# A change to a kernel

A Trainium2 kernel in raw Bass. Each change is traced through the code before it is run; then its result is given, and at the end why.

## The inputs

From the reference program:

~~~python
kernel_name = 'mk_prb_d1_jaxref_r8_58ccf2'
_drawn_inputs = setup_inputs
def setup_inputs(seed: int=0):
    np.random.seed(seed)
    _w = jnp.asarray
    def _L0_attn_setup():
        import jax, jax.numpy as jnp
        import numpy as np
        B, S, D = (2, 256, 256)
        N_HEADS, N_KV_HEADS = (16, 4)
        HEAD_DIM = D // N_HEADS
        def _apply_rope(xh, positions):
            Dh = xh.shape[-1]
            half = Dh // 2
            freqs = 1.0 / 10000.0 ** (jnp.arange(half, dtype=jnp.float32) / half)
            angles = positions[:, None].astype(jnp.float32) * freqs[None, :]
            cos, sin = (jnp.cos(angles), jnp.sin(angles))
            xp = xh.reshape(*xh.shape[:-1], half, 2)
            x0, x1 = (xp[..., 0], xp[..., 1])
            r0 = x0 * cos - x1 * sin
            r1 = x0 * sin + x1 * cos
            return jnp.stack([r0, r1], axis=-1).reshape(xh.shape)
        key = jax.random.key(seed)
        ks = jax.random.split(key, 5)
        x = jax.random.normal(ks[0], (B, S, D), dtype=jnp.float32)
        W_q = jax.random.normal(ks[1], (D, D), dtype=jnp.float32) * 0.02
        W_k = jax.random.normal(ks[2], (D, N_KV_HEADS * HEAD_DIM), dtype=jnp.float32) * 0.02
        W_v = jax.random.normal(ks[3], (D, N_KV_HEADS * HEAD_DIM), dtype=jnp.float32) * 0.02
        W_o = jax.random.normal(ks[4], (D, D), dtype=jnp.float32) * 0.02
        return {'x': x, 'W_q': W_q, 'W_k': W_k, 'W_v': W_v, 'W_o': W_o}
    _L0_attn_in = _L0_attn_setup()
    def _L0_ffn_setup():
        import jax, jax.numpy as jnp
        import numpy as np
        NUM_EXPERTS = 8
        TOP_K = 2
        HIDDEN = 256
        INTER = 256
        SWIGLU_LIMIT = 7.0
        BATCH, SEQ = (4, 256)
        key = jax.random.key(seed)
        k0, k1, k2, k3, k4 = jax.random.split(key, 5)
        x = jax.random.normal(k0, (BATCH, SEQ, HIDDEN), jnp.float32)
        Wr = jax.random.normal(k1, (HIDDEN, NUM_EXPERTS), jnp.float32) * 0.02
        Wg = jax.random.normal(k2, (NUM_EXPERTS, HIDDEN, INTER), jnp.float32) * 0.02
        Wu = jax.random.normal(k3, (NUM_EXPERTS, HIDDEN, INTER), jnp.float32) * 0.02
        Wd = jax.random.normal(k4, (NUM_EXPERTS, INTER, HIDDEN), jnp.float32) * 0.02
        return {'hidden_states': x, 'Wr': Wr, 'Wg': Wg, 'Wu': Wu, 'Wd': Wd}
    _L0_ffn_in = _L0_ffn_setup()
    _d = {'L0_attn_x': _L0_attn_in['x'], 'L0_attn_W_q': _L0_attn_in['W_q'], 'L0_attn_W_k': _L0_attn_in['W_k'], 'L0_attn_W_v': _L0_attn_in['W_v'], 'L0_attn_W_o': _L0_attn_in['W_o'], 'L0_ffn_Wr': _L0_ffn_in['Wr'], 'L0_ffn_Wg': _L0_ffn_in['Wg'], 'L0_ffn_Wu': _L0_ffn_in['Wu'], 'L0_ffn_Wd': _L0_ffn_in['Wd']}
    _x0 = _d['L0_attn_x']
    _d['L0_attn_x'] = jax.random.normal(jax.random.fold_in(jax.random.key(seed), 1), (2, 1024, 256), dtype=_x0.dtype)
    del _x0
    return _d
def setup_inputs(seed=0):
    import zlib
    import numpy as np
    out = dict(_drawn_inputs(seed))
    spreads = {}
    factors = {'L0_attn_W_q': 8.0,
     'L0_attn_W_k': 8.0,
     'L0_attn_W_v': 8.0,
     'L0_attn_W_o': 8.0,
     'L0_ffn_Wr': 5.458,
     'L0_ffn_Wg': 4.736,
     'L0_ffn_Wu': 4.683,
     'L0_ffn_Wd': 4.686}
    for name, (base, spread) in spreads.items():
        noise = np.random.default_rng([zlib.crc32(name.encode()), seed]).standard_normal(out[name].shape)
        drawn = base * np.exp(spread * noise) if base else spread * noise
        out[name] = jnp.asarray(drawn.astype(out[name].dtype))
    for name, factor in factors.items():
        out[name] = (out[name] * factor).astype(out[name].dtype)
    return out
~~~

## The kernel

This version passes the check below. Parts that the changes do not touch are left out, as marked.

~~~python
import math
from contextlib import ExitStack
import numpy as np
import concourse.bass as bass
from concourse import mybir
F32 = mybir.dt.float32
F32R = mybir.dt.float32r
BF16 = mybir.dt.bfloat16
I32 = mybir.dt.int32
U32 = mybir.dt.uint32
ALU = mybir.AluOpType
ACT = mybir.ActivationFunctionType
X_AXIS = mybir.AxisListType.X
P = 128
HD = 16
LN_EPS = 1e-5
CLAMP = 7.0
FAR = 3.0e38
def build(nc, x, w_q, w_k, w_v, w_o, w_r, w_g, w_u, w_d, cos_t, sin_t, out):
    B, S, D = x.shape
    C = D // P
    NH = w_q.shape[1] // HD
    KV = w_k.shape[1] // HD
    R = NH // KV
    E, _, F = w_g.shape
    NT = B * S // P
    ST_T = S // P
    G = B * KV
    HALF = S // 2
    KT = S // P
    QT = HALF // P
# ... lines 32 to 50 stand in the diff
        def sb(name, shape, dt=F32):
            return ctx.enter_context(nc.sbuf_tensor(name, shape, dt))
        def sem(name):
            return ctx.enter_context(nc.semaphore(name))
# ... lines 55 to 57 left out
        KC = KV // 2
        attn_t = big[:, 0:KC * B * S].rearrange("p (c t) -> p c t", c=KC)
        probs = [big[:, KC * B * S + i * R * HALF:KC * B * S + (i + 1) * R * HALF]
                 .rearrange("p (r q) -> p r q", r=R) for i in range(2)]
        xs = sb("xs", [P, NT, D])
        xn = sb("xn", [P, NT, D])
        xn_t = [sb(f"xn_t{k}", [P, C, HALF]) for k in range(2 * B)]
        wqk = sb("wqk", [P, C, (NH + KV) * HD])
        wvr = sb("wvr", [P, C, KV * HD + E])
# ... lines 67 to 76 stand in the diff
        std = [sb(f"std{h}", [P, TB]) for h in range(2)]
        rstd = [sb(f"rstd{h}", [P, TB]) for h in range(2)]
        neg_shift = [sb(f"neg_shift{h}", [P, TB]) for h in range(2)]
        eps = sb("eps", [P, 1])
        v_all = sb("v_all", [P, NT, KV * HD])
        ident = sb("ident", [P, P])
        earlier = sb("earlier", [P, P])
# ... lines 84 to 116 left out
        rows = [in_spare(i, D) for i in range(4)]
# ... lines 118 to 125 left out
        qs = [sb(f"qs{i}", [P, 2, HALF], F32R) for i in range(4)]
        ka = [sb(f"ka{p}", [P, 2, HALF], F32R) for p in range(2)]
        kb = [sb(f"kb{p}", [P, 2, HALF], F32R) for p in range(2)]
        ms = [sb(f"ms{p}", [P, 2, HALF], F32R) for p in range(2)]
        ones_r = sb("ones_r", [P, P], F32R)
        v_st = [sb(f"v_st{p}", [P, KT, 32]) for p in range(2)]
        mx = [sb(f"mx{h}", [P, R * QT, 2]) for h in range(2)]
        neg_mx = sb("neg_mx", [P, R * QT])
# ... lines 134 to 141 stand in the diff
        hot_tile = spare.bitcast(BF16)[:, 2 * NT * P:2 * NT * (P + SLOTS)].rearrange("p (n w) -> p n w", w=SLOTS)
        y_got = [rope_a[0][:, k * D:(k + 1) * D] for k in range(2)]
        fin = [rope_a[1 + i // 2][:, i % 2 * D:(i % 2 + 1) * D] for i in range(4)]
        bank = [ctx.enter_context(nc.psum_tensor(f"bank{i}", [P, 1024], F32)) for i in range(4)]
# ... lines 146 to 149 left out
        pj_ps = [[half_bank(i) for i in ((4, 5, 6) if k % 2 else (0, 1, 3))] for k in range(2 * B)]
# ... lines 151 to 159 left out
        mx_ps = [half_bank(4), half_bank(5), half_bank(6)]
        o_ps = half_bank(7)
        wo_ps = mx_ps
# ... lines 163 to 170 left out
        stacks_padded = sem("stacks_padded")
# ... lines 172 to 185 left out
        rope_done = sem("rope_done")
# ... lines 187 to 209 left out
        act_t_ready = sem("act_t_ready")
        y_ready = sem("y_ready")
        y_copied = sem("y_copied")
# ... lines 213 to 225 stand in the diff
        exp_done = sem("exp_done")
        products_done = sem("products_done")
        o_free = sem("o_free")
# ... lines 229 to 237 left out
        BLOCKS = 2 * B
        PARTS = [(k, 2) for k in range(BLOCKS - 1)] + [(k, m) for k in range(BLOCKS) for m in range(2)] + [(BLOCKS - 1, 2)]
        NP = len(PARTS)
        VECTOR_COS = (3, 5, 7)
        AHEAD = 2
# ... lines 243 to 249 stand in the diff
            if k == BLOCKS - 1:
                return pj_ps[k][m]
            return xn_t[k][:, m, :] if m < 2 else rope_hi[k][:, 0:HALF].bitcast(F32)
        def stored_before(q):
            return sum(32 if PARTS[o][1] < 2 else 64 for o in range(q % 3, q, 3))
        SHARED = 15
        def shared_with(t):
            n = t - (SLOTS - SHARED)
            return list(range(4 * STEPS * n // SHARED, 4 * STEPS * (n + 1) // SHARED))
        def out_tiles(n):
            return (range(0, KT), range(KT, KT + QT), range(KT + QT, NT))[n]
        def first_use(k):
            return 4 * k + (k > 0)
# ... lines 263 to 275 stand in the diff
            for k in range(2 * B):
                sp.dma_start(xs[:, k * TB:(k + 1) * TB, :], xt[:, k * TB:(k + 1) * TB, :]).then_inc(x_loaded[k], 16)
            wo_rows = w_o.rearrange("(r c s d) n -> r s d c n", r=R, s=2, d=HD)
            with sp.Fori(0, E) as e:
                for c in range(C):
                    sp.dma_start(wgu[:, e, c, 0:F], w_g[e, c * P:(c + 1) * P, :]).then_inc(experts_loaded, 16)
                    sp.dma_start(wgu[:, e, c, F:2 * F], w_u[e, c * P:(c + 1) * P, :]).then_inc(experts_loaded, 16)
                    sp.dma_start(wdn[:, e, c, :], w_d[e, c * P:(c + 1) * P, :]).then_inc(experts_loaded, 16)
            for r in range(R):
                for s in range(2):
                    sp.dma_start(wo_s[32 * r + HD * s:32 * r + HD * (s + 1), :, :], wo_rows[r, s]).then_inc(wo_loaded, 16)
            def store_part(q):
                k, m = PARTS[q]
                n, done = q % 3, qk_stored[q % 3]
                b, cols = k // 2, slice(k % 2 * HALF, (k % 2 + 1) * HALF)
                sp.wait_ge(lo_ready, q + 1)
                if m < 2:
                    q_rows = q_hl[b, 8 * m:8 * m + 8, :, cols].rearrange("n (s d) q -> s n d q", s=2)
                    sp.dma_start(q_rows[0], rope_hi[n][:, 0:HALF].bitcast(F32)).then_inc(done, 16)
                    sp.dma_start(q_rows[1], rope_lo[n][:, 0:HALF].bitcast(F32)).then_inc(done, 16)
                else:
                    for j, half in enumerate((rope_hi, rope_hi, rope_lo, rope_lo)):
                        sp.dma_start(k_st[b, :, HD * j:HD * (j + 1), k % 2, :],
                                     half[n][0:KV * HD, :].bitcast(F32)).then_inc(done, 16)
            def store_y(t, i):
                sp.wait_ge(y_copied, t + 1)
                sp.dma_start(rows_out[bass.ts(t, P), :], y_s[i]).then_inc(y_stored[i], 16)
            for q in range(NP):
# ... lines 304 to 306 left out
            for t in range(NP - 2, NP):
                store_y(t, t % 4)
            def load_q(g, h, i):
                b, kv = g // KV, g % KV
                src = q_hl[b].rearrange("(r k) d q -> k d r q", k=KV)[kv][:, :, h * HALF:(h + 1) * HALF]
                for s in range(2):
                    for j in range(2):
                        rows_from = STACK * s + 2 * HD * j
                        sp.dma_start(qs[i][rows_from:rows_from + 2 * HD, :, :].bitcast(F32),
# ... lines 316 to 328 stand in the diff
                        sp.dma_start(ms[i][row:row + 1, :, :].rearrange("o j (t c) -> o (j t) c", c=P).bitcast(F32),
                                     part[i][STEPS * s:STEPS * (s + 1), :].bitcast(F32)).then_inc(m_loaded[i], 16)
            for m in range(3):
                sp.wait_ge(qk_stored[m], stored_before(NP + m))
# ... lines 333 to 339 left out
            with sp.Fori(NP // 4, SLOTS // 4 - 2) as j:
                for i in range(4):
                    store_y(4 * j + i, i)
            for t in range(4 * (SLOTS // 4 - 2), SLOTS - 9):
# ... lines 344 to 350 stand in the diff
            def period(g, p, last):
                sp.wait_ge(st_ready, 2 * KT * 2 * g + 1)
                load_kb(g + 1, 1 - p)
                if not last:
                    sp.wait_ge(mx_scored, NI * (2 * g + 2) - 1)
# ... lines 356 to 362 stand in the diff
                        load_q(g + 2, h, 2 * p + h)
            with sp.Fori(0, G // 2 - 1) as j:
                for p in range(2):
                    period(2 * j + p, p, False)
            period(G - 2, 0, True)
            sp.wait_ge(mx_taken, taken(2 * G, 1))
            load_m(1)
            for t in range(NT):
                sp.wait_ge(fin_ready, t + 1)
                sp.dma_start(out_t[:, t, :], fin[t % 4]).then_inc(stored[t % 4], 16)
            for i in range(4):
                sp.wait_ge(stored[i], 16 * NT // 4)
        @block.gpsimd
        def _(pool):
# ... lines 377 to 398 left out
                pool.memset(v_st[p][:, :, HD + 1:], 0.0).then_inc(pool_made, 1)
                pool.memset(v_st[p][:, :, HD:HD + 1], 1.0).then_inc(pool_made, 1)
            pool.wait_ge(pool_made, 16)
# ... lines 402 to 409 stand in the diff
                    out=rows[t % 4], out_offset=None, in_=xn_d[:, :],
                    in_offset=bass.IndirectOffsetOnAxis(ap=token_of[:, t:t + 1], axis=0)).then_inc(rows_loaded[t % 4], 16)
            def times_cos(q):
                (k, m), n, rows_q = PARTS[q], q % 3, part_rows(q)
                if not vector_cos(q):
# ... lines 415 to 418 left out
                    pool.tensor_tensor(rope_a[n][0:rows_q, 0:HALF], projected(k, m)[0:rows_q, :],
                                       cos_s[0:rows_q, k % 2 * HALF:(k % 2 + 1) * HALF], ALU.mult).then_inc(cos_done, 1)
            def times_sin(q):
                (k, m), n, rows_q = PARTS[q], q % 3, part_rows(q)
                pool.wait_ge(swapped, q + 1)
                pool.tensor_tensor(rope_b[n][0:rows_q, :], rope_b[n][0:rows_q, :],
                                   sin_s[0:rows_q, k % 2 * HALF:(k % 2 + 1) * HALF], ALU.mult).then_inc(sin_done, 1)
# ... lines 426 to 432 left out
            pool.wait_ge(xn_stored, 16 * 2 * B)
# ... lines 434 to 438 left out
            for t in range(4, SLOTS):
# ... lines 440 to 442 left out
                if q < NP:
# ... lines 444 to 446 left out
            def stage_v(g, p):
                pool.tensor_copy(v_st[p][:, :, 0:HD],
                                 v_all[:, (g // KV) * ST_T:(g // KV + 1) * ST_T, (g % KV) * HD:(g % KV + 1) * HD]).then_inc(v_staged, 1)
            pool.wait_ge(vr_taken, 4 * B)
# ... lines 451 to 455 left out
            def mix_tile(t):
                for k in range(2):
                    pool.indirect_dma_start(
                        out=y_got[k][:, :], out_offset=None, in_=rows_out[:, :],
                        in_offset=bass.IndirectOffsetOnAxis(ap=place_i[:, k * NT + t:k * NT + t + 1], axis=0)
# ... lines 461 to 466 left out
                pool.tensor_tensor(y_got[0][:, :], y_got[0][:, :], y_got[1][:, :], ALU.add).then_inc(mix, 1)
                pool.wait_ge(mix, 4 * t + 3)
                pool.tensor_tensor(xs[:, t, :], xs[:, t, :], y_got[0][:, :], ALU.add).then_inc(mix, 1)
                pool.wait_ge(mix, 4 * t + 4)
            MIX_UNITS = 12
            for u in range(2 * G - 1):
# ... lines 473 to 481 left out
                if g % 2 and g < G - 1:
                    pool.wait_ge(attn_ready, g + h)
                    q0 = g // KV * S + h * HALF
                    pool.tensor_copy(attn_t[:, g % KV // 2, q0:q0 + HALF], o_t[h]).then_inc(o_t_free, 1)
                if h and g < G - 2:
# ... lines 487 to 489 left out
        def _(act):
            def by_chunk(w):
                return w.rearrange("(c p) n -> p c n", p=P)
            act.dma_start(wvr[:, :, 0:KV * HD], by_chunk(w_v)).then_inc(small_loaded, 16)
            act.dma_start(wvr[:, :, KV * HD:], by_chunk(w_r)).then_inc(small_loaded, 16)
# ... lines 495 to 498 left out
            def copy_columns(k):
                for c in range(C):
                    act.wait_ge(tr_ready, C * k + c + 1)
                    act.activation(xn_t[k][:, c, :], tr_ps[c], ACT.Copy).then_inc(xn_t_ready, 1)
# ... lines 503 to 506 left out
            for k in range(2 * B):
# ... lines 508 to 510 left out
                for j in range(TB // 2, TB):
                    last = act.activation(xn[:, k * TB + j, :], xs[:, k * TB + j, :], ACT.Identity,
                                          bias=neg_shift[k % 2][:, j:j + 1], scale=rstd[k % 2][:, j:j + 1])
# ... lines 514 to 516 left out
            copy_columns(2 * B - 1)
            act.wait_ge(diff_ready, 1)
            act.activation(gate_t[:, 1, :], gate_t[:, 0, :], ACT.Exp).then_inc(gate_exp, 1)
            for k in range(BLOCKS - 1):
                act.wait_ge(pj_ready, 3 * (k + 1))
                for m in range(3):
                    rows_m = (P, P, KV * HD)[m]
                    act.activation(projected(k, m)[0:rows_m, :], pj_ps[k][m][0:rows_m, :], ACT.Copy).then_inc(pj_copied, 1)
            act.wait_ge(hot_tile_ready, 1)
            act.activation(in_tile[:, :, 1, :], hot_tile, ACT.Copy, scale=partition_no[:, 0:1]).then_inc(in_tile_ready, 1)
            def high_part(q):
                n, rows_q = q % 3, part_rows(q)
                act.wait_ge(rope_done, q + 1)
                if q >= 3:
# ... lines 531 to 548 stand in the diff
                                   ACT.Copy).then_inc(rows_t_ready, 1)
                if not first:
# ... lines 551 to 557 stand in the diff
            for q in range(AHEAD - 1):
                high_part(q)
            for t in range(NP):
# ... lines 561 to 575 stand in the diff
                        act.wait_ge(products_done, s - 1)
                    for j in range(2):
# ... lines 578 to 590 stand in the diff
            for b in range(B):
                for h in range(2):
                    k = 2 * b + h
                    t0 = b * ST_T + h * TB
# ... lines 595 to 611 left out
                    for j in range(TB // 2):
                        last = nc.vector.tensor_scalar(xn[:, t0 + j, :], xs[:, t0 + j, :], mean_var[h][:, j, 0:1],
                                                       rstd[h][:, j:j + 1], ALU.subtract, ALU.mult)
                    last.then_inc(xn_ready, 1)
            for b in range(B):
                for h in range(2):
# ... lines 618 to 620 left out
                    vr = vr_ps[k][:, 0:TB * (KV * HD + E)].rearrange("p (t n) -> p t n", t=TB)
                    nc.vector.tensor_copy(v_all[:, t0:t0 + TB, :], vr[:, :, 0:KV * HD]).then_inc(vr_taken, 1)
                    nc.vector.tensor_copy(logits[:, t0:t0 + TB, :], vr[:, :, KV * HD:]).then_inc(vr_taken, 1)
# ... lines 624 to 629 left out
            dve.wait_ge(vr_taken, 4 * B)
            numbers = expert_no[:, 0:NT, :]
            def pick(lg, k):
                link(nc.vector.tensor_reduce(top[:, k, :], lg[:, :, :], X_AXIS, ALU.max))
                link(nc.vector.tensor_tensor(cand[:, :, :], lg[:, :, :],
                                             top[:, k, :].unsqueeze(2).to_broadcast([P, NT, E]), ALU.is_ge))
                link(nc.vector.scalar_tensor_tensor(cand[:, :, :], cand[:, :, :], -float(E), numbers,
                                                    ALU.mult, ALU.add))
                link(nc.vector.tensor_reduce(choice[:, k, :], cand[:, :, :], X_AXIS, ALU.min))
# ... lines 639 to 641 left out
            link(nc.vector.scalar_tensor_tensor(logits2[:, :, :], onehot[:, 0, :, :], -FAR, logits[:, :, :],
                                                ALU.mult, ALU.add))
            pick(logits2, 1)
            nc.vector.engine_nop().then_inc(choices_ready, 1)
            nc.vector.tensor_tensor(gate_t[:, 0, :], top[:, 1, :], top[:, 0, :], ALU.subtract).then_inc(diff_ready, 1)
# ... lines 647 to 649 left out
            src, step = 0, 1
            while step < 2 * NT:
                a, z = sums[src], sums[1 - src]
                nc.vector.tensor_copy(z[:, 0:step, :], a[:, 0:step, :])
                link(nc.vector.tensor_tensor(z[:, step:, :], a[:, step:, :], a[:, 0:2 * NT - step, :], ALU.add))
                src, step = 1 - src, 2 * step
            incl = sums[src]
            link(nc.vector.tensor_tensor(over[:, :, :], incl[:, 2 * NT - 1, :].unsqueeze(2).to_broadcast([P, E, NT]),
                                         limit[:, :, :], ALU.is_gt))
            link(nc.vector.reduce_sum(n_tiles[:, :], over[:, :, :], axis=X_AXIS))
            csrc, step = 1, 1
            while step < E:
                a, z = cum[csrc] if step > 1 else n_tiles, cum[1 - csrc]
                nc.vector.tensor_copy(z[:, 0:step], a[:, 0:step])
                link(nc.vector.tensor_tensor(z[:, step:], a[:, step:], a[:, 0:E - step], ALU.add))
                csrc, step = 1 - csrc, 2 * step
            ends = cum[csrc]
            link(nc.vector.tensor_tensor(n_tiles[:, :], ends[:, :], n_tiles[:, :], ALU.subtract))
            link(nc.vector.tensor_scalar(n_tiles[:, :], n_tiles[:, :], float(P), None, ALU.mult))
            link(nc.vector.tensor_tensor(totals[:, :, :].rearrange(flat), incl[:, :, :].rearrange(flat), total_ps, ALU.subtract))
            link(nc.vector.tensor_tensor(totals[:, :, :].rearrange(flat), totals[:, :, :].rearrange(flat),
                                         rank_ps, ALU.add))
            link(nc.vector.tensor_tensor(totals[:, :, :], totals[:, :, :],
                                         n_tiles[:, :].unsqueeze(1).to_broadcast([P, 2 * NT, E]), ALU.add))
            link(nc.vector.tensor_tensor(totals[:, :, :].rearrange(flat), totals[:, :, :].rearrange(flat),
                                         onehot[:, :, :, :].rearrange("p k t e -> p (k t e)"), ALU.mult))
            link(nc.vector.reduce_sum(place[:, :], totals[:, :, :], axis=X_AXIS))
# ... lines 677 to 681 left out
            dve.wait_ge(xn_stored, 16 * 2 * B)
            dve.wait_ge(tr_ready, C * 2 * B)
# ... lines 684 to 690 left out
                                        row_no[:, :].unsqueeze(1).to_broadcast([P, 8, P]), ALU.is_equal).then_inc(in_row_ready, 1)
            def rope_sum(q):
                if 1 <= q <= NP:
# ... lines 694 to 708 stand in the diff
                    dve.wait_ge(hi_ready, q - 1)
                    dve.wait_ge(rope_done, q - 1)
                    if q >= 5:
                        dve.wait_ge(qk_stored[n], stored_before(q - 2))
                    cols_q = part_cols(q - 2)
                    nc.vector.tensor_tensor(rope_lo[n][0:rows_q, 0:cols_q], rope_a[n][0:rows_q, 0:cols_q],
                                            rope_hi[n][0:rows_q, 0:cols_q].bitcast(F32), ALU.subtract).then_inc(lo_ready, 1)
                if q < NP:
                    (k, m), n, rows_q = PARTS[q], q % 3, part_rows(q)
# ... lines 718 to 721 left out
                    if q >= 3:
                        dve.wait_ge(rope_done, q - 2)
                    nc.vector.stream_shuffle(rope_b[n][0:rows_q, :], projected(k, m)[0:rows_q, :],
                                             [d ^ 1 for d in range(32)]).then_inc(swapped, 1)
                    if vector_cos(q):
                        dve.wait_ge(hi_ready, q - 2)
                        dve.wait_ge(lo_ready, q - 2)
                        nc.vector.tensor_tensor(rope_a[n][0:rows_q, 0:HALF], projected(k, m)[0:rows_q, :],
                                                cos_s[0:rows_q, k % 2 * HALF:(k % 2 + 1) * HALF], ALU.mult).then_inc(cos_done, 1)
# ... lines 731 to 733 left out
            link(nc.vector.reduce_sum(slot_e[:, :], slot_ge[:, :, :], axis=X_AXIS))
# ... lines 735 to 737 left out
            nc.vector.tensor_tensor(token_of[:, :], inverse_ps[:, SLOTS:], token_part[:, :], ALU.add).then_inc(tokens_ready, 1)
            dve.wait_ge(gate_exp, 1)
            link(nc.vector.tensor_scalar(gate_t[:, 2, :], gate_t[:, 1, :], 1.0, None, ALU.add))
            link(nc.vector.reciprocal(gate[:, 0, :], gate_t[:, 2, :]))
            nc.vector.tensor_tensor(gate[:, 1, :], gate_t[:, 1, :], gate[:, 0, :], ALU.mult).then_inc(gates_ready, 1)
# ... lines 743 to 761 stand in the diff
            def split_maxima(v, h, i, sent):
                dve.wait_ge(mx_scored, i)
                if sent is not None:
                    dve.wait_ge(m_loaded[h], sent)
                turned = mx_ps[TURN % 3][0:R * QT, 0:P]
                nc.vector.tensor_copy(m_hi[h][:, :], turned).then_inc(m_hi_ready, 1)
                dve.wait_ge(m_hi_ready, v + 1)
                nc.vector.tensor_tensor(m_lo[h][:, :], turned, m_hi[h][:, :].bitcast(F32), ALU.subtract).then_inc(mx_taken, 1)
            def first_max(n):
                v, k = n // (2 * STEPS), n // 2 % STEPS
                if n % 2 == 0:
                    take_a(v, v, k)
                else:
                    take_b(v, v, k)
                    if v and k == 0:
                        split_maxima(0, 0, scored(1, TURN), None)
                    if k == STEPS - 1:
                        join_maxima(v, v)
            def expert(t, i):
                dve.wait_ge(silu_ready, t + 1)
                nc.vector.tensor_scalar(act_g[i], act_g[i], CLAMP, -CLAMP, ALU.min, ALU.max).then_inc(clip_done, 1)
                dve.wait_ge(clip_done, t + 1)
                nc.vector.tensor_tensor(act_h[i], gu_ps[i][:, F:2 * F], act_g[i], ALU.mult).then_inc(act_ready, 1)
# ... lines 785 to 789 left out
            for t in range(NP):
                expert(t, t % 2)
# ... lines 792 to 795 left out
            with dve.Fori(NP // 4, (SLOTS - SHARED) // 4) as j:
                for i in range(4):
                    expert(4 * j + i, i % 2)
                    take_y(4 * j + i - 2, (i + 2) % 4, i % 2, 16 * (j - 1 if i < 2 else j))
            for t in range(SLOTS - SHARED, SLOTS):
                todo = shared_with(t)
                for n in todo[0:1]:
                    first_max(n)
                expert(t, t % 2)
# ... lines 805 to 809 left out
            def turn_output(u, first=False):
                dve.wait_ge(products_done, KT * (u + 1))
                if not first:
# ... lines 813 to 821 left out
            def group(g, p, first=False):
                for h in range(2):
                    u = 2 * g + h
                    begun = first and h == 0
                    for k in range(STEPS):
# ... lines 827 to 831 left out
                        if k == STEPS - 2 and p == h and not begun:
                            turn_back(g - 1 + h, 1 - h)
                        take_b(u + 2, h, k)
                        if k == 0:
                            split_maxima(u + 1, 1 - h, scored(u + 2, TURN), None if begun else 64 * (g + h))
                    turn_output(u, first and h == 0)
            for g in range(G - 1):
                group(g, g % 2, first=g == 0)
            u = 2 * G - 2
            join_maxima(u + 1, 1)
            invert_sums(u - 1)
            split_maxima(u + 1, 1, NI * (u + 2), 64 * (G - 1))
            def finish(n):
                for t in out_tiles(n):
# ... lines 846 to 848 left out
                    nc.vector.tensor_tensor(fin[t % 4], wo_ps[t % 3][:, 0:D], xs[:, t, :], ALU.add).then_inc(fin_ready, 1)
# ... lines 850 to 854 left out
            nc.vector.transpose(attn_t[:, KC - 1, (B - 1) * S:(B - 1) * S + HALF], o_n[0]).then_inc(attn_ready, 1)
# ... lines 856 to 862 left out
            nc.vector.transpose(attn_t[:, KC - 1, (B - 1) * S + HALF:B * S], o_n[1]).then_inc(attn_ready, 1)
            finish(2)
        @block.tensor
        def _(pe):
            mm = nc.tensor.matmul
# ... lines 868 to 879 left out
            for k in range(2 * B):
                if k < 2 * B - 1:
                    columns(k + 1)
                pe.wait_ge(xn_t_ready, C * (k + 1))
                for j in range(TB):
                    for c in range(C):
                        last = mm(vr_ps[k][:, j * NV:(j + 1) * NV], xn_t[k][:, c, j * P:(j + 1) * P], wvr[:, c, :],
                                  start=(c == 0), stop=(c == C - 1))
                last.then_inc(vr_ready, 1)
            def queries_keys(k, parts=(0, 1, 2)):
                for m in parts:
                    rows_m = (P, P, KV * HD)[m]
                    if k >= 2:
                        pe.wait_ge(pj_copied, 3 * (k - 2) + m + 1)
                    for c in range(C):
                        last = mm(pj_ps[k][m][0:rows_m, :], wqk[:, c, m * P:m * P + rows_m], xn_t[k][:, c, :],
                                  start=(c == 0), stop=(c == C - 1))
                    last.then_inc(pj_ready, 1)
            pe.wait_ge(vr_taken, 4 * B)
# ... lines 899 to 901 left out
            mm(rank_ps, earlier[:, :], hot, start=True, stop=True)
            mm(total_ps, ones[:, :], hot, start=True, stop=True).then_inc(counts_ready, 1)
            for k in range(1, 2 * B - 1):
                queries_keys(k)
            queries_keys(2 * B - 1, [0])
            pe.wait_ge(in_tile_ready, 2)
            for n in range(2 * NT):
                if n % 8 == 0:
                    pe.wait_ge(in_row_ready, n // 8 + 1)
                last = mm(inverse_ps, in_row[:, n, :], in_tile[:, n, :, :].rearrange("p s w -> p (s w)"),
                          start=(n == 0), stop=(n == 2 * NT - 1))
            last.then_inc(inverse_ready, 1)
            queries_keys(2 * B - 1, [1, 2])
            def score_first(v, q, p, k, ready=None):
                i, j, rows = first_use(k), k // QT, slice(k % QT * P, (k % QT + 1) * P)
# ... lines 917 to 923 stand in the diff
            def score_second(v, q, p, k, ready):
# ... lines 925 to 944 stand in the diff
                nc.tensor.transpose(mx_ps[TURN % 3][0:R * QT, 0:P], neg_mx[:, :], ident[:, :]).then_inc(mx_scored, 1)
            def first_max(n):
                v, k = n // (2 * STEPS), n // 2 % STEPS
                if n % (2 * STEPS) == 0:
                    pe.wait_ge(q_loaded[v], 64)
                if n % 2 == 0:
                    score_first(v, v, 0, k, before_first(v, k) if v or k else None)
# ... lines 952 to 958 stand in the diff
            def expert_of(i):
                return pe.snap(expert_reg[i], min_val=0, max_val=E - 1)
            def to_columns(t, i):
                for c in range(C):
                    last = nc.tensor.transpose(xt_ps[i % 2][:, c * P:(c + 1) * P], rows[i][:, c * P:(c + 1) * P], ident[:, :])
                last.then_inc(xt_ready, 1)
            def gate_up(t, i):
                e = expert_of(i)
                pe.wait_ge(rows_t_ready, t + 1)
                for c in range(C):
                    last = mm(gu_ps[i % 2][:, :], rows_t[i % 2][:, c, :], wgu[:, e, c, :], start=(c == 0), stop=(c == C - 1))
# ... lines 970 to 977 left out
            def down(t, i, reused, y=None):
# ... lines 979 to 982 left out
                for c in range(C):
                    last = mm(y_ps[i % 2] if y is None else y, act_t[i % 2][:, c, :], wdn[:, e, c, :], start=(c == 0), stop=(c == C - 1))
                last.then_inc(y_ready, 1)
            def expert(t, i, loads, first=False, last=False, beside=()):
                def products(n):
                    for x in n:
                        first_max(x)
                gate_up(t, i)
                products(beside[0:1])
                if not last:
                    load_expert(t + 1, (i + 1) % 4)
                if not first:
                    act_columns(t - 1, i - 1, not isinstance(t, int) or t >= 2)
                if not last:
                    pe.wait_ge(rows_loaded[(i + 1) % 4], loads)
                    to_columns(t + 1, (i + 1) % 4)
                products(beside[1:2])
                if not isinstance(t, int) or t >= 2:
                    down(t - 2, (i - 2) % 4, not isinstance(t, int) or t >= 3)
                products(beside[2:])
# ... lines 1003 to 1006 left out
            to_columns(0, 0)
            for t in range(NP):
                expert(t, t % 4, 16 * ((t + 1) // 4 + 1), first=t == 0)
# ... lines 1010 to 1016 stand in the diff
            act_columns(SLOTS - 1, (SLOTS - 1) % 4)
            down(SLOTS - 2, (SLOTS - 2) % 4, True)
            down(SLOTS - 1, (SLOTS - 1) % 4, False, last_y_ps)
            def scores(q, v, p, kt, s, j):
# ... lines 1021 to 1023 left out
                half = [slice(STACK * i, STACK * (i + 1)) for i in range(2)]
                keys = slice(kt % QT * P, (kt % QT + 1) * P)
                for i in range(2):
                    mm(out[i], ones_r[half[i], :], ms[v][half[i], j, :], start=True, stop=False)
                for i in range(2):
                    last = mm(out[i], kb[p][half[i], kt // QT, keys], qs[q][half[i], j, :], start=False, stop=True)
                last.then_inc(st_ready, 1)
            def values(p, kt, s, u):
                pe.wait_ge(exp_done, 2 * (s + 1))
                if kt == 0:
                    pe.wait_ge(o_free, u + 1)
                for r in range(R):
                    last = mm(o_ps[32 * r:32 * (r + 1), :], v_st[p][:, kt, :], probs[kt % 2][:, r, :],
                              start=(kt == 0), stop=(kt == KT - 1))
                last.then_inc(products_done, 1)
            pe.wait_ge(kb_loaded[0], 32)
# ... lines 1040 to 1043 left out
            def project_tile(t, chunks):
                for c in chunks:
                    if c == 0:
                        if t >= 3:
                            pe.wait_ge(fin_ready, t - 2)
                        if t == 0:
                            pe.wait_ge(wo_loaded, 16 * 2 * R)
                            pe.wait_ge(o_t_free, 2 + 2 * (G - 2) // 2)
                            pe.wait_ge(mx_taken, taken(2 * G, 1))
                    if c == KC - 1 and t == KT:
                        pe.wait_ge(attn_ready, G - 1)
                    if c == KC - 1 and t == KT + QT:
                        pe.wait_ge(attn_ready, G)
                    last = mm(wo_ps[t % 3][:, 0:D], attn_t[:, c, t * P:(t + 1) * P], wo_s[:, c, :],
# ... lines 1058 to 1060 left out
            def project(n, kt):
                jobs = [(t, c) for t in out_tiles(n) for c in range(KC)]
                for t, c in jobs[len(jobs) * kt // KT:len(jobs) * (kt + 1) // KT]:
                    project_tile(t, [c])
            def group(g, p, last):
                for h in range(2):
                    u = 2 * g + h
                    ahead = 2 * (1 - p) + h
                    for kt in range(KT):
                        s = KT * u + kt
                        if not last:
                            if kt == 0:
                                pe.wait_ge(q_loaded[ahead], 64 * ((g - p) // 2 + p) + 64)
                                if h == 0:
                                    pe.wait_ge(ka_loaded[1 - p], 32 * ((g - p) // 2 + p) + 32)
                            score_first(u + 2, ahead, 1 - p, kt, before_first(u + 2, kt))
                        if last and h == 0 and kt == 0:
                            turn_maxima(u + 1, taken(u + 2, 0))
                        if kt == KT - 1 and h == 0:
                            pe.wait_ge(m_loaded[1], 64 * (g + 1))
                        if kt == KT - 1 and h == 1 and not last:
                            pe.wait_ge(kb_loaded[1 - p], 32 * ((g - p) // 2 + p) + 32)
                            pe.wait_ge(m_loaded[0], 64 * (g + 2))
                        for j in range(2):
                            if kt < KT - 1:
                                scores(2 * p + h, h, p, kt + 1, s + 1, j)
                            elif h == 0:
                                scores(2 * p + 1, 1, p, 0, s + 1, j)
                            elif not last:
                                scores(2 * (1 - p), 0, 1 - p, 0, s + 1, j)
# ... lines 1091 to 1097 stand in the diff
                            pe.wait_ge(v_staged, g + 1)
                        values(p, kt, s, u)
            with pe.Fori(0, G // 2 - 1) as j:
                for p in range(2):
                    group(2 * j + p, p, False)
            group(G - 2, 0, False)
            group(G - 1, 1, True)
# ... lines 1105 to 1120 left out
def kernel(**inputs):
# ... lines 1122 to 1127 left out
    args = [nc.dram_tensor(n, a.shape, F32, kind="ExternalInput").ap() for n, a in arrays.items()]
    out = nc.dram_tensor("out", arrays["in_L0_attn_x"].shape, F32, kind="ExternalOutput").ap()
# ... lines 1130 to 1132 left out
~~~

## The check

Each version is built for the chip and then run in the instruction-level simulator with its race detector on. The run must end, and the outputs must be finite and agree with the reference within bounds. A version can fail by a data race, a semaphore race, a deadlock, NaN or inf, wrong values, a read of memory that it has not written, or a refusal by the build. The simulator fills memory that was never written with NaN and refuses most reads of bytes that still belong to an earlier tile.

## Change 1, to the kernel above

~~~diff
--- before.py
+++ after.py
@@ -32,19 +32,18 @@
     TB = 4
     STACK = 4 * HD
     QUART = HALF // 2
-    KCOLS = HALF + QUART
     SLOTS = 2 * NT + E - 1
     STEPS = R // 2 * QT
     TURN = 4
     NI = 4 * STEPS + 1
-    NTAKEN = 3 * STEPS + 1
+    NTAKEN = 4 * STEPS + 1
     NV = KV * HD + E
     assert C == 2 and R == 4 and KT == 8 and QT == 4 and E == 8 and HALF == 512 and F == 256
     assert B == 2 and TB * P == HALF
     xt = x.rearrange("b (t p) d -> p (b t) d", p=P)
     out_t = out.rearrange("b (t p) d -> p (b t) d", p=P)
     q_hl = nc.dram_tensor("q_hl", [B, NH, 2 * HD, S], F32, kind="Internal").ap()
-    k_st = nc.dram_tensor("k_st", [B, KV, STACK, 2, KCOLS], F32, kind="Internal").ap()
+    k_st = nc.dram_tensor("k_st", [B, KV, STACK, 2, HALF], F32, kind="Internal").ap()
     xn_d = nc.dram_tensor("xn_d", [NT * P, D], F32, kind="Internal").ap()
     rows_out = nc.dram_tensor("rows_out", [SLOTS * P, D], F32, kind="Internal").ap()
     with ExitStack() as ctx:
@@ -67,10 +66,10 @@
         wo_s = sb("wo_s", [P, KV // 2, D])
         cos_s = sb("cos_s", [P, S])
         sin_s = sb("sin_s", [P, S])
-        rope_a = [sb(f"rope_a{m}", [P, KCOLS]) for m in range(3)]
+        rope_a = [sb(f"rope_a{m}", [P, HALF]) for m in range(3)]
         rope_b = [sb(f"rope_b{m}", [P, HALF]) for m in range(3)]
-        rope_hi = [sb(f"rope_hi{m}", [P, KCOLS], F32R) for m in range(3)]
-        rope_low = sb("rope_low", [P, 3, KCOLS], F32R)
+        rope_hi = [sb(f"rope_hi{m}", [P, HALF], F32R) for m in range(3)]
+        rope_low = sb("rope_low", [P, 3, HALF], F32R)
         rope_lo = [rope_low[:, m, :] for m in range(3)]
         stats = [sb(f"stats{h}", [P, TB, 6]) for h in range(2)]
         mean_var = [sb(f"mean_var{h}", [P, TB, 2]) for h in range(2)]
@@ -134,8 +133,6 @@
         m_hi = [sb(f"m_hi{h}", [R * QT, P], F32R) for h in range(2)]
         m_lo = [sb(f"m_lo{h}", [R * QT, P], F32R) for h in range(2)]
         rden = sb("rden", [P, HALF // 32])
-        gain = [xn_t[0][:, i, :] for i in range(2)]
-        larger = xn_t[1][:, 0, :]
         in_row = spare.bitcast(BF16)[:, 0:2 * NT * P].rearrange("p (n w) -> p n w", w=P)
         in_tile = rope_low[:, :, :].rearrange("p m q -> p (m q)").bitcast(BF16)[:, 0:2 * NT * 2 * SLOTS].rearrange(
             "p (n s w) -> p n s w", s=2, w=SLOTS)
@@ -213,13 +210,11 @@
         y_stored = [sem(f"y_stored{i}") for i in range(4)]
         q_loaded = [sem(f"q_loaded{i}") for i in range(4)]
         m_loaded = [sem(f"m_loaded{i}") for i in range(2)]
-        k_summed = sem("k_summed")
         ka_loaded = [sem(f"ka_loaded{p}") for p in range(2)]
         kb_loaded = [sem(f"kb_loaded{p}") for p in range(2)]
         v_staged = sem("v_staged")
         mx_scored = sem("mx_scored")
         mx_taken = sem("mx_taken")
-        gain_ready = sem("gain_ready")
         neg_mx_ready = sem("neg_mx_ready")
         m_hi_ready = sem("m_hi_ready")
         st_ready = sem("st_ready")
@@ -243,7 +238,7 @@
         def part_rows(q):
             return P if PARTS[q][1] < 2 else KV * HD
         def part_cols(q):
-            return HALF if PARTS[q][1] < 2 else KCOLS
+            return HALF if PARTS[q][1] < 2 else HALF
         def vector_cos(q):
             return PARTS[q][0] == BLOCKS - 1 or q in VECTOR_COS
         def projected(k, m):
@@ -263,13 +258,7 @@
         def scored(v, i):
             return NI * v + i + (1 if isinstance(v, int) and v == 0 and i < TURN else 0)
         def taken(v, n):
-            return NTAKEN * v + n - 1 + (1 if isinstance(v, int) and v == 0 and n < TURN else 0)
-        def took_a(k):
-            return 3 * k + (2 if k else 1)
-        def took_b1(k):
-            return took_a(k) + 1
-        def took_b0(k):
-            return took_a(k) + 2
+            return NTAKEN * v + n - 1 + (1 if isinstance(v, int) and v == 0 and n <= TURN else 0)
         block = ctx.enter_context(nc.Block())
         @block.sync
         def _(sp):
@@ -316,13 +305,13 @@
                                      src[:, s::2, :]).then_inc(q_loaded[i], 16)
             def load_ka(g, p):
                 src = k_st[g // KV, g % KV]
-                sp.dma_start(ka[p][0:STACK, :, :].bitcast(F32), src[:, :, QUART:KCOLS]).then_inc(ka_loaded[p], 16)
-                sp.dma_start(ka[p][STACK:P, :, :].bitcast(F32), src[:, :, 0:HALF]).then_inc(ka_loaded[p], 16)
+                for s in range(2):
+                    sp.dma_start(ka[p][STACK * s:STACK * (s + 1), :, :].bitcast(F32), src).then_inc(ka_loaded[p], 16)
             def load_kb(g, p):
                 src = k_st[g // KV, g % KV]
                 for s in range(2):
                     sp.dma_start(kb[p][STACK * s:STACK * (s + 1), :, :].bitcast(F32),
-                                 src[:, :, 0:HALF]).then_inc(kb_loaded[p], 16)
+                                 src).then_inc(kb_loaded[p], 16)
             def load_m(i):
                 for s in range(2):
                     for row, part in ((STACK * s, m_hi), (STACK * s + 1, m_lo)):
@@ -344,7 +333,7 @@
                 store_y(t, t % 4)
             for t in range(SLOTS - 9, SLOTS - 5):
                 store_y(t, t % 4)
-            sp.wait_ge(mx_taken, taken(1, TURN))
+            sp.wait_ge(mx_taken, taken(1, TURN + 1))
             load_m(0)
             for t in range(SLOTS - 5, SLOTS):
                 store_y(t, t % 4)
@@ -356,7 +345,7 @@
                     load_ka(g + 2, p)
                 for h in range(2):
                     u = 2 * g + h
-                    sp.wait_ge(mx_taken, taken(u + 2, TURN))
+                    sp.wait_ge(mx_taken, taken(u + 2, TURN + 1))
                     load_m(1 - h)
                     if not last:
                         sp.wait_ge(st_ready, 2 * KT * (u + 1))
@@ -402,8 +391,6 @@
             for m in ms:
                 pool.memset(m[:, :, :].bitcast(F32), 0.0).then_inc(stacks_padded, 1)
             pool.memset(ones_r[:, :].bitcast(F32), 1.0).then_inc(stacks_padded, 1)
-            for m in mx:
-                pool.memset(m[:, 0:STEPS, 1:2], -FAR).then_inc(stacks_padded, 1)
             pool.sem_inc(o_t_free, 2)
             def gather_rows(t):
                 pool.indirect_dma_start(
@@ -531,18 +518,9 @@
                     act.wait_ge(qk_stored[n], stored_before(q))
                 act.activation(rope_hi[n][0:rows_q, 0:part_cols(q)], rope_a[n][0:rows_q, 0:part_cols(q)],
                                ACT.Copy).then_inc(hi_ready, 1)
-            def take_gain(v, k):
-                i = first_use(k)
-                act.wait_ge(mx_scored, scored(v, i))
-                act.activation(gain[k % 2], mx_ps[i % 3], ACT.Relu).then_inc(gain_ready, 1)
-            def first_gains(items):
-                for n in items:
-                    if n % 2 == 0:
-                        take_gain(n // (2 * STEPS), n // 2 % STEPS)
-            def expert(t, i, first=False, last=False, beside=()):
+            def expert(t, i, first=False, last=False):
                 act.wait_ge(gu_ready, t + 1)
                 act.activation(act_g[i], gu_ps[i][:, 0:F], ACT.Silu).then_inc(silu_ready, 1)
-                first_gains(beside[0:1])
                 if not last:
                     act.wait_ge(xt_ready, t + 2)
                     act.activation(rows_t[1 - i].rearrange("p c n -> p (c n)"), xt_ps[1 - i],
@@ -551,7 +529,6 @@
                     act.wait_ge(ht_ready, t)
                     act.activation(act_t[1 - i].rearrange("p c n -> p (c n)"), ht_ps[1 - i],
                                    ACT.Copy).then_inc(act_t_ready, 1)
-                first_gains(beside[1:])
             act.wait_ge(xt_ready, 1)
             act.activation(rows_t[0].rearrange("p c n -> p (c n)"), xt_ps[0],
                            ACT.Copy).then_inc(rows_t_ready, 1)
@@ -561,15 +538,15 @@
                 expert(t, t % 2, first=t == 0)
                 if t + AHEAD - 1 < NP:
                     high_part(t + AHEAD - 1)
-            with act.Fori(NP // 2, (SLOTS - SHARED) // 2) as j:
+            with act.Fori(NP // 2, SLOTS // 2 - 1) as j:
                 for i in range(2):
                     expert(2 * j + i, i)
-            for t in range(SLOTS - SHARED, SLOTS):
-                expert(t, t % 2, last=t == SLOTS - 1, beside=shared_with(t))
+            for t in range(2 * (SLOTS // 2 - 1), SLOTS):
+                expert(t, t % 2, last=t == SLOTS - 1)
             act.wait_ge(ht_ready, SLOTS)
             act.activation(act_t[(SLOTS - 1) % 2].rearrange("p c n -> p (c n)"), ht_ps[(SLOTS - 1) % 2],
                            ACT.Copy).then_inc(act_t_ready, 1)
-            def exps(u, first=False, ahead=True):
+            def exps(u, first=False):
                 for kt in range(KT):
                     s = KT * u + kt
                     if not first or kt >= 2:
@@ -578,13 +555,9 @@
                         act.wait_ge(st_ready, 2 * s + j + 1)
                         act.activation(probs[kt % 2][:, 2 * j:2 * j + 2, :].rearrange("p r q -> p (r q)"),
                                        st_ps[j][:, :], ACT.Exp, scale=1.0 / math.sqrt(HD)).then_inc(exp_done, 1)
-                    if ahead:
-                        take_gain(u + 2, kt)
             exps(0, True)
-            with act.Fori(1, 2 * G - 2) as u:
+            with act.Fori(1, 2 * G) as u:
                 exps(u)
-            for u in range(2 * G - 2, 2 * G):
-                exps(u, ahead=False)
         @block.vector
         def _(dve):
             dve.sem_inc(o_free, 1)
@@ -694,15 +667,8 @@
                     n, rows_q = (q - 1) % 3, part_rows(q - 1)
                     dve.wait_ge(cos_done, q)
                     dve.wait_ge(sin_done, q)
-                    added = nc.vector.tensor_tensor(rope_a[n][0:rows_q, 0:HALF], rope_a[n][0:rows_q, 0:HALF],
-                                                    rope_b[n][0:rows_q, :], ALU.add)
-                    if PARTS[q - 1][1] < 2:
-                        added.then_inc(rope_done, 1)
-                    else:
-                        added.then_inc(k_summed, 1)
-                        dve.wait_ge(k_summed, sum(PARTS[o][1] == 2 for o in range(q)))
-                        nc.vector.tensor_tensor(rope_a[n][0:rows_q, HALF:KCOLS], rope_a[n][0:rows_q, 0:QUART],
-                                                rope_a[n][0:rows_q, QUART:HALF], ALU.subtract).then_inc(rope_done, 1)
+                    nc.vector.tensor_tensor(rope_a[n][0:rows_q, :], rope_a[n][0:rows_q, :],
+                                            rope_b[n][0:rows_q, :], ALU.add).then_inc(rope_done, 1)
             def rope_step(q):
                 if 2 <= q <= NP + 1:
                     n, rows_q = (q - 2) % 3, part_rows(q - 2)
@@ -743,19 +709,17 @@
             for q in range(1, AHEAD):
                 rope_sum(q)
                 rope_step(q)
+            def take(v, h, k, n):
+                i, part = first_use(k) + n, (0, 1, 1, 0)[n]
+                dve.wait_ge(mx_scored, scored(v, i))
+                nc.vector.reduce_max(mx[h][:, part * STEPS + k, n // 2:n // 2 + 1], mx_ps[i % 3],
+                                     axis=X_AXIS).then_inc(mx_taken, 1)
             def take_a(v, h, k):
-                i = first_use(k) + 1
-                dve.wait_ge(mx_scored, scored(v, i))
-                nc.vector.reduce_max(mx[h][:, STEPS + k, 0:1], mx_ps[i % 3], axis=X_AXIS).then_inc(mx_taken, 1)
+                for n in range(2):
+                    take(v, h, k, n)
             def take_b(v, h, k):
-                i = first_use(k) + 2
-                dve.wait_ge(mx_scored, scored(v, i))
-                nc.vector.reduce_max(mx[h][:, STEPS + k, 1:2], mx_ps[i % 3], axis=X_AXIS).then_inc(mx_taken, 1)
-                dve.wait_ge(mx_scored, scored(v, i + 1))
-                dve.wait_ge(gain_ready, STEPS * v + k + 1)
-                nc.vector.tensor_tensor_reduce(larger, mx_ps[(i + 1) % 3], gain[k % 2], scale=1.0, scalar=-FAR,
-                                               op0=ALU.add, op1=ALU.max,
-                                               accum_out=mx[h][:, k, 0:1]).then_inc(mx_taken, 1)
+                for n in range(2, 4):
+                    take(v, h, k, n)
             def join_maxima(v, h):
                 dve.wait_ge(mx_taken, taken(v, NTAKEN))
                 nc.vector.tensor_reduce(neg_mx[:, :], mx[h][:, :, :], X_AXIS, ALU.max, negate=True).then_inc(neg_mx_ready, 1)
@@ -917,7 +881,7 @@
                 if ready is not None:
                     pe.wait_ge(mx_taken, ready)
                 low, high = mx_ps[i % 3], mx_ps[(i + 1) % 3]
-                mm(low.rearrange("p (c n) -> p c n", c=2), qs[q][0:STACK, j, rows], ka[p][0:STACK, :, QUART:HALF],
+                mm(low.rearrange("p (c n) -> p c n", c=2), qs[q][0:STACK, j, rows], ka[p][0:STACK, :, 0:QUART],
                    start=True, stop=True).then_inc(mx_scored, 1)
                 mm(high.rearrange("p (c n) -> p c n", c=2), qs[q][STACK:P, j, rows], ka[p][STACK:P, :, 0:QUART],
                    start=True, stop=True).then_inc(mx_scored, 1)
@@ -925,20 +889,15 @@
                 i, j, rows = first_use(k) + 2, k // QT, slice(k % QT * P, (k % QT + 1) * P)
                 if ready is not None:
                     pe.wait_ge(mx_taken, ready)
-                pe.wait_ge(gain_ready, STEPS * v + k + 1)
                 high, low = mx_ps[i % 3], mx_ps[(i + 1) % 3]
                 mm(high.rearrange("p (c n) -> p c n", c=2), qs[q][STACK:P, j, rows], ka[p][STACK:P, :, QUART:HALF],
                    start=True, stop=True).then_inc(mx_scored, 1)
-                mm(low.rearrange("p (c n) -> p c n", c=2), qs[q][0:STACK, j, rows], ka[p][0:STACK, :, 0:QUART],
+                mm(low.rearrange("p (c n) -> p c n", c=2), qs[q][0:STACK, j, rows], ka[p][0:STACK, :, QUART:HALF],
                    start=True, stop=True).then_inc(mx_scored, 1)
             def before_first(v, k):
-                if k == 0:
-                    return taken(v, 0)
-                return taken(v, took_b0(0) if k == 1 else took_b1(k - 1))
+                return taken(v, first_use(k) - 1)
             def before_second(v, k):
-                if k == 0:
-                    return taken(v, 0)
-                return taken(v, TURN if k == 1 else took_b0(k - 1))
+                return taken(v, first_use(k) + 1)
             def turn_maxima(v, ready):
                 pe.wait_ge(neg_mx_ready, v + 1)
                 pe.wait_ge(mx_taken, ready)
@@ -952,7 +911,7 @@
                 else:
                     score_second(v, v, 0, k, before_second(v, k) if v or k else None)
                     if v and k == 0:
-                        turn_maxima(0, taken(1, took_a(0)))
+                        turn_maxima(0, taken(1, 2))
             expert_reg = [pe.alloc_register(f"expert{i}") for i in range(4)]
             def load_expert(t, i):
                 pe.reg_load(expert_reg[i], slot_ei[0:1, bass.ds(t, 1)])
@@ -1010,7 +969,7 @@
             with pe.Fori(NP // 4, (SLOTS - SHARED) // 4) as j:
                 for i in range(4):
                     expert(4 * j + i, i, 16 * (j + 1 + (i + 1) // 4))
-            pe.wait_ge(stacks_padded, 5)
+            pe.wait_ge(stacks_padded, 3)
             pe.wait_ge(ka_loaded[0], 32)
             for t in range(SLOTS - SHARED, SLOTS):
                 expert(t, t % 4, 16 * ((t + 1) // 4 + 1), last=t == SLOTS - 1, beside=shared_with(t))
@@ -1091,7 +1050,7 @@
                         if not last:
                             score_second(u + 2, ahead, 1 - p, kt, before_second(u + 2, kt))
                             if kt == 0:
-                                turn_maxima(u + 1, taken(u + 2, took_a(0)))
+                                turn_maxima(u + 1, taken(u + 2, 2))
                         if last:
                             project(h, kt)
                         if h == 0 and kt == 0:
~~~

### Trace

1. The diff in order.
   - NTAKEN becomes 4*STEPS+1, KCOLS goes, and `k_st`, `rope_a`, `rope_hi` and `rope_low` shrink to HALF columns. `gain`, `larger`, `k_summed` and `gain_ready` go.
   - `part_cols` returns HALF. `taken` uses `n <= TURN`, and `took_*` go.
   - SP: `load_ka` and `load_kb` read all of `k_st`; the waits before `load_m` use TURN+1.
   - Pool: the `mx` padding memsets go.
   - ACT: the gain copies go, and the expert and exps loops are re-split.
   - DVE: the key subtraction goes; four `reduce_max` per step go to `mx`.
   - PE: `ka` column ranges change, the `gain_ready` wait goes, `before_first` and `before_second` get new formulas, the turn waits use `taken(.., 2)`, and `stacks_padded` 3 replaces 5.

2. Constants. NT=16, E=8, so SLOTS=39. STEPS=8, TURN=4, NI=33 and NTAKEN=33. BLOCKS=4, NP=12. `first_use` gives 0, 5, 9, ..., 29, and the last item is 32.

3. Shrunk buffers. `in_tile` needs 2*16*2*39 = 2496 bf16 and `rope_low` holds 3*512*2 = 3072. `y_got` and `fin` end at column 512. The key store writes 512 columns into HALF. These fit.

4. Do the new products cover all keys? First, low takes rows 0:STACK of `qs` with `ka` 0:QUART, and high takes rows STACK:P with 0:QUART. Second, both take QUART:HALF. `load_ka` now puts the same source in both row halves, so columns match. The results go to `mx` entries (k,0), (8+k,0), (8+k,1), (k,1) for n=0..3. All 16x2 entries are written before `join_maxima`, so the dropped padding has no reader. The arithmetic is right.

5. `stacks_padded`: two `ms` memsets and one for `ones_r` make 3, and PE waits for 3. It agrees.

6. Does `taken` count correctly? For v=0 there are 32 takes and no turn. For v>=1 there are 4, then `split_maxima`, then 28, so 33. Total through position n of v>=1 is 33v-1+n, which is the formula. For v=0, n=4 gives 4 and n=6 gives 5 (items 0..3 and 5). `join_maxima` waits 32 and 65 for v=0 and 1, equal to the totals. The last split reaches 33*2G = `taken(2*G, 1)`. Counts close.

7. SP's `taken(1, 5)` is 37 = 32+4+1, which includes the split that writes `m_lo`, and `m_hi` precedes it. The loop form `taken(u + 2, TURN + 1)` means the same.

8. Bank reuse for k>=1. `score_first` writes banks i%3 and (i+1)%3 with i=first_use(k); the later one was last used by item i-2, so i-1 positions are needed, and `before_first` gives that. For k=1: item 5 (bank 2) and item 6 (bank 0) need items 2 and 3, and `taken(v, 4)` covers them. `score_second` writes items fu+2 and fu+3 over fu-1 and fu, needing fu+1 positions. For k=1: items 7 and 8 over the turn (4) and item 5, `taken(v, 6)`. For k=7: items 31 and 32 over 28 and 29, `taken(v, 30)`. These close.

9. Bank reuse at k=0 with v>=1. `taken(v, -1)` = 33v-2 leaves only item 32 of v-1 (bank 2) untaken, while items 0 and 1 use banks 0 and 1. `before_second(v, 0)` = 33v covers item 32 and item 0. Turn item 4 is in bank 1, last used by item 1, and `taken(v, 2)` covers it. In order.

10. Bank reuse at v=0, k=0. The call is `score_second(v, v, 0, k, before_second(v, k) if v or k else None)`, so `ready` is None and no `mx_taken` wait is issued. Items are 2 and 3: `high` is `mx_ps[2]` and `low` is `mx_ps[3 % 3]` = `mx_ps[0]`. Item 0 was written there by `score_first`. Its reader is DVE's `take(0, 0, 0, 0)`, a `reduce_max` of `mx_ps[0]`. What orders that read before item 3's matmul? Formerly `pe.wait_ge(gain_ready, STEPS * v + k + 1)`, value 1, met after ACT had read item 0; that wait is deleted here.

11. Could something between the calls supply the order? `shared_with(24)` is range(0, 32//15) = [0, 1]. PE at t=24 runs `gate_up`, then `first_max(0)`, `load_expert(25)`, `act_columns(23, ..)`, a wait on `rows_loaded`, `to_columns(25)`, then `first_max(1)`. DVE at t=24 runs `first_max(0)` before `expert(24)`. The newest DVE result that transposing tile 23's activations needs is `act_ready` from `expert(23)`, which sits before the `reduce_max` of item 0 in DVE's queue. `rows_loaded` comes from a Pool DMA, and `to_columns` prints no wait. `down(22)` follows `first_max(1)`. The body of `act_columns` is left out; nothing printed makes it depend on tile 24. `act_ready` of tile 24, which would follow the take, is consumed by `act_columns(24)` only at t=25.

12. Consequence. Item 3's matmul writes the `mx_ps[0]` half bank with no edge from DVE's read of it. The Trainium skill's PSUM page says a TensorE write and a VectorE read of one bank and quadrant must be semaphore-guarded, since the hardware does not arbitrate. PE's `mx_scored` increments order item 0's write before the read, not the read before the next write.

13. Remaining places. ACT's expert loop: Fori(6, 18) covers t=12..35 and the tail 36..38, with parity kept and 39 tiles in total. `exps` covers u=1..2G-1. `rope_sum` increments `rope_done` once per part, as before. For progress, each PE wait asks for takes of items already issued, so no cycle shows. `reduce_max` from PSUM to an SBUF fp32 column has one PSUM input and is legal.

14. Weighing. Values, counts and progress hold everywhere; the one fault is the missing guard on item 3 of the very first score step. On a fast DVE the data would still be right, but the pair of accesses is unordered on every schedule, so the race detector should report it: PE write of `mx_ps[0]` against the DVE `reduce_max`. The forecast is a data race; the residual doubt is the unprinted body of `act_columns`.

Verdict before the run: it fails with a data race (chance of passing: 8 in 100).

### Result

The version failed with a data race.

~~~text
PsumBankConflict: PSUM bank conflict (core 0): DVE READ(bank2) and the earlier PE WRITE(bank2) both use PSUM bank 4, partitions 0-31, and nothing orders them: the earlier instruction is PE instruction #320 and engine DVE is only synchronized with PE instructions through #313.
Prior Instruction I-4175 :  PE Matmult out=[dt.float32@bank2_set:[[1024, 128], [1, 512]]] in=[dt.float32r@ka0_set+256:[[1024, 64], [512, 2], [1, 256]], dt.float32r@qs0_set:[[1024, 64], [1, 128]]] start_tensor_calc=True stop_tensor_calc=True tile_size=(64, 128) tile_position=(0, 0)  update:S[mx_scored]++1
Current Instruction I-1874 : DVE TensorReduce wait:S[mx_scored]>=1 out=[dt.float32@mx0_set:[[32, 128], [1, 1]]] in=[dt.float32@bank2_set:[[1024, 128], [1, 512]]] op=AluOpType.max axis=AxisListType.X  update:S[mx_taken]++1
~~~

## Trying a fix

Step 10 found it. PE instruction #320, reading `ka0_set+256` into PSUM bank 4, is item 3 in `mx_ps[0]`; the DVE `TensorReduce` waiting for `mx_scored` 1 reads item 0. `before_second(0, 0)` is `taken(0, 1)`, or 1, exactly the missing wait.

~~~diff
--- before.py
+++ after.py
@@ -910,5 +910,5 @@
                     score_first(v, v, 0, k, before_first(v, k) if v or k else None)
                 else:
-                    score_second(v, v, 0, k, before_second(v, k) if v or k else None)
+                    score_second(v, v, 0, k, before_second(v, k))
                     if v and k == 0:
                         turn_maxima(0, taken(1, 2))
~~~

PE now waits for `mx_taken` 1 before items 2 and 3, so item 0's read precedes the overwrite. DVE takes item 0 at the head of t=24, from a product already issued, so no cycle appears. Later steps keep their values, and `score_first` at v=0, k=0 has no earlier item to guard. The remaining risk is a second fault hidden by this one, perhaps an order formerly supplied by the deleted ACT waits. Chance of passing: 85 in 100.

The patched version passed the check.

The run confirms that PE's wait for `mx_taken` 1 orders item 0's read before item 3; the patched version was not run on a chip. The patch cures the fault. Because the wait stands before both matmuls, item 2, which goes to `mx_ps[2]`, gives up a possible overlap with that read; the deleted `gain_ready` wait stood at the same place. No other printed call needs this mend.

## Why change 1 failed

The deciding rule is in the Trainium skill's PSUM page: a TensorE write meeting a VectorE read in one bank and quadrant raises `PSUM_COLLISION`, and the reader mostly gets wrong data. Before the change, ACT's Relu read item 0 and incremented `gain_ready`, for which PE waited even where `ready` was `None`. A chip is exposed whenever DVE has not finished reading item 0 when PE reaches item 3: the two accesses then collide, or the read comes after the write and finds item 3's scores. Neither version was run on a chip.

The trace in hindsight. The forecast was right. Steps 10 and 11 decided it, and step 12 named the same pair as the message. Step 11 rested on the left-out body of `act_columns`; the message settles that doubt, since it finds the two accesses unordered.

To carry over. When a change moves a read of a buffer to another engine and deletes the old reader's semaphore, check every write that waited on that semaphore, the first trip included. A wait passed as `None` there may have been covered only by the deleted one.
